# A change to a kernel

A Trainium2 kernel in raw Bass. Each change is traced through the code before it is run; then its result is given, and at the end why.

## The inputs

From the reference program:

~~~python
kernel_name = 'mk_lm_tower_d1_tok_ids768_r4_3e7bb3'
~~~

The reference program's inputs, by name, type and shape:

~~~text
x: int32 [64, 128]
fside_BSS_adj_cooc: float32 [64, 128, 128]
itok_BS_1_30519: int32 [64, 128]
fside_BSS_adj_het: float32 [64, 128, 128]
itok_BS_0_30521: int32 [64, 128]
fside_BSS_adj_isg: float32 [64, 128, 128]
itok_BS_1_30520: int32 [64, 128]
L0_tok_word_emb: float32 [30522, 192]
L0_tok_pos_emb: float32 [128, 192]
L0_tok_W_cooc: float32 [16, 192]
L0_tok_b_cooc: float32 [16]
L0_tok_W_het: float32 [16, 192]
L0_tok_b_het: float32 [16]
L0_tok_W_isg: float32 [16, 192]
L0_tok_b_isg: float32 [16]
L0_tok_W_proj: float32 [192, 240]
L0_tok_b_proj: float32 [192]
L0_tok_ln_gamma: float32 [192]
L0_tok_ln_beta: float32 [192]
L0_attn_w1: float32 [16, 3]
L0_attn_b1: float32 [16]
L0_attn_w2: float32 [16, 16]
L0_attn_b2: float32 [16]
L0_attn_w3: float32 [192, 16]
L0_attn_b3: float32 [192]
L0_attn_freq: float32 [16]
L0_attn_deltas_abs: float32 [192]
L0_attn_bias: float32 [192]
L0_ffn_Wr: float32 [8, 192]
L0_ffn_Wi: float32 [8, 768, 192]
L0_ffn_bi: float32 [8, 768]
L0_ffn_Wo: float32 [8, 192, 768]
L0_ffn_bo: float32 [8, 192]
~~~

## The kernel

This version passes the check below. Parts that the changes do not touch are left out, as marked.

~~~python
from contextlib import ExitStack
import concourse.bass as bass
from concourse import mybir
B, S, D = 64, 128, 192
V = 30522
GRAPHS, GD = 3, 16
E, F = 8, 768
D0 = 128
D1 = D - D0
PG = D1 + GRAPHS * GD
Q = 4
NQ = B // Q
FC = F // 128
WE = 2 * F + FC * D
BLOB = WE + FC + D
XROW = 2 * D + 4
TS = 256
NT = 2 * B * S // TS + E
NC = NT * TS // 128
CC = 8
NCH = D // CC
RING = 4
P8 = 2 * Q
KG = GRAPHS * Q
GRP = 4 * Q
XR = 4
W3 = 3
PICKS = 4
NFFT = 2 * S
EPS_TOK, EPS_LN = 1e-12, 1e-5
TWO_PI = 6.283185307179586
# ... lines 32 to 34 left out
MAGIC = 12582912.0
SPARE = TS
def tower(nc, t, out):
    fp32, bf16, i32, u32 = mybir.dt.float32, mybir.dt.bfloat16, mybir.dt.int32, mybir.dt.uint32
    ALU, ACT, AX = mybir.AluOpType, mybir.ActivationFunctionType, mybir.AxisListType
    ctx = ExitStack()
    with ctx:
        def sb(name, shape, dt=fp32):
            return ctx.enter_context(nc.sbuf_tensor(name, shape, dt))
        def sem(name):
            return ctx.enter_context(nc.semaphore(name))
        def repeat(ap, at, n):
            dims = [list(d) for d in ap.ap]
            dims.insert(at, [0, n])
            return bass.AP(tensor=ap.tensor, offset=ap.offset, ap=dims)
        def reverse(ap):
            dims = [list(d) for d in ap.ap]
            step, n = dims[-1]
            dims[-1] = [-step, n]
            return bass.AP(tensor=ap.tensor, offset=ap.offset + step * (n - 1), ap=dims)
        def after(eng, semaphore, value):
            if not isinstance(value, int) or value > 0:
                eng.wait_ge(semaphore, value)
        def steps(eng, n, body, first=1, last=0):
            for it in range(first):
                body(it)
            with eng.Fori(first, n - last) as it:
                body(it)
            for it in range(n - last, n):
                body(it)
        out_rows = out[0:B * S, :].rearrange("(b s) d -> b s d", s=S)
        kpad_d = nc.dram_tensor("kpad_d", (D, NFFT), fp32).ap()
        xtab_d = nc.dram_tensor("xtab_d", (B * S, XROW // 2), fp32).ap()
        blob_d = nc.dram_tensor("blob_d", (E, 128, BLOB), fp32).ap()
# ... lines 69 to 74 left out
        cst = sb("cst", [128, 128 + 128 + 256 + 128 + 1 + NC + 2 * B])
        mean_w = sb("mean_w", [128, 1])
        diag = sb("diag", [128, 2 * KG, 2 * KG])
        ids_i = sb("ids_i", [128, 1 + GRAPHS, B], i32)
# ... lines 79 to 86 left out
        wr = sb("wr", [128, 2, E])
        junk = sb("junk", [128, 1])
        filt = sb("filt", [128, 2, 4])
        small = sb("small", [16, 3 + 16 + 16 + D + 128])
# ... lines 91 to 93 left out
        adj_s = sb("adj_s", [128, 2, GRAPHS, Q, 128])
        grow_s = sb("grow_s", [2 * KG, D])
        gt_s = sb("gt_s", [128, 2, 2 * KG])
        xt0 = sb("xt0", [128, P8 * 128])
        xt1 = sb("xt1", [128, P8 * 128])
        ys = sb("ys", [128, P8, D])
        start = ys[:, :, :].rearrange("p b d -> p (b d)")
        pos, bproj = start[:, 0:D], start[:, D:2 * D]
        posT0, posT1 = start[:, 2 * D:2 * D + 128], start[0:D1, 2 * D + 128:2 * D + 256]
        dec = start[:, 2 * D + 256:2 * D + 512].rearrange("p (c t) -> p c t", c=2)
        sinb = start[0:16, 2 * D + 512:2 * D + 1152].rearrange("p (n t) -> p n t", n=5)
        stats = sb("stats", [128, GRP, 6])
        mv = sb("mv", [128, GRP, 2])
        rs = sb("rs", [128, 3, GRP])
        ln1 = sb("ln1", [128, P8])
        ln2 = sb("ln2", [128, 2, P8])
        ln3 = sb("ln3", [128, 2, B])
        Hs = sb("Hs", [128, B, D])
        U = sb("U", [128, D * B])
        Ut = U[:, :].rearrange("p (c b) -> p c b", b=B)
        wst = sb("wst", [128, WE])
        blob = sb("blob", [128, BLOB])
        xn = U[:, 0:2 * Q * D].rearrange("p (a q d) -> p a q d", a=2, q=Q)
        xrows = U[:, 2 * Q * D:2 * Q * D + XR * Q * XROW // 2]
        xrow_f = xrows.rearrange("p (a q x) -> p a q x", a=XR, q=Q)
        xrow = xrows.bitcast(bf16).rearrange("p (a q x) -> p a q x", a=XR, q=Q)
        old_adj = adj_s[:, :, :, :, :].rearrange("p a j q h -> p (a j q h)")
        xnT0 = old_adj[:, 0:2 * Q * 128].rearrange("p (a n) -> p a n", a=2)
        xnT1 = old_adj[0:D1, 2 * Q * 128:4 * Q * 128].rearrange("p (a n) -> p a n", a=2)
        lg = sb("lg", [128, Q, E])
        top = sb("top", [128, 2, Q, E])
        topi = sb("topi", [128, Q, E], u32)
        wsm = sb("wsm", [128, 2, 4, Q])
        e01 = sb("e01", [128, 2, B])
        rt = ev_g[:, :, :, :, :].rearrange("p a g q d -> p (a g q d)")
        toep = rt[:, 0:RING * CC * 128].rearrange("p (a c t) -> p a c t", a=RING, c=CC)
        at = [0]
        def carve(n):
            at[0] += n
            assert at[0] <= 2 * GRAPHS * Q * D
            return rt[:, at[0] - n:at[0]]
        oh = [carve(E * B).rearrange("p (e b) -> p e b", e=E) for _ in range(2)]
        sl = carve(E * B).rearrange("p (e b) -> p e b", e=E)
        run = carve(E * B).rearrange("p (e b) -> p e b", e=E)
        onesf = carve(B)
        ohb = sb("ohb", [128, E, B], bf16)
        cnt = carve(4 * E).rearrange("p (a e) -> p a e", a=4)
        slot = carve(2 * B).rearrange("p (b k) -> p b k", k=2)
        slq = carve(2 * B).rearrange("p (b k) -> p b k", k=2)
        slp = carve(2 * B).rearrange("p (b k) -> p b k", k=2)
        sloti = sb("sloti", [128, 3, B, 2], i32)
        cnti = sb("cnti", [128, 2, E], i32)
        row_k = sb("row_k", [128, NC])
        row_o = carve(NC)
        row_v = carve(2 * B).rearrange("p (b k) -> p b k", k=2)
        id_f = carve(NC)
        id_g = sb("id_g", [128, NC], i32)
        id_s = sb("id_s", [128, NC], i32)
        eidf = carve(NT * E).rearrange("p (t e) -> p t e", e=E)
        eidr = carve(NT)
        eid = sb("eid", [1, NT], i32)
        tp = wst[:, 0:2 * CC * 128].rearrange("p (a c t) -> p a c t", a=2, c=CC)
        hot_p = wst[:, 0:2 * PICKS * 128].rearrange("p (a r n) -> p a r n", a=2, r=PICKS)
# ... lines 157 to 160 left out
        def carve_h(n):
            at_h[0] += n
            assert at_h[0] <= D * B
            return flat[:, at_h[0] - n:at_h[0]]
# ... lines 165 to 174 left out
        bank = [ctx.enter_context(nc.psum_tensor(f"bank{i}", [128, 512], fp32)) for i in range(8)]
# ... lines 176 to 224 left out
        gap_ready = sem("gap_ready")
        exp_done = sem("exp_done")
        wts_done = sem("wts_done")
# ... lines 228 to 247 left out
        N_LOADS = 27
        @block.sync
        def _(sp):
            n = [0]
            def load(dst, src):
                n[0] += 1
                sp.dma_start(dst, src).then_inc(loaded, 16)
# ... lines 255 to 277 left out
            def load_adj(i, p):
                for j in range(GRAPHS):
                    sp.dma_start(adj_s[:, p, j, :, :],
                                 t["adj"][j][bass.ds(i * Q, Q), :, :].rearrange("b g h -> g b h")).then_inc(adj_in[p], 16)
# ... lines 282 to 291 left out
            def load_toep(c, s):
                src = bass.AP(tensor=kpad_d.tensor, offset=c * (CC * NFFT), ap=[[1, 128], [NFFT, CC], [1, 128]])
                sp.dma_start(toep[:, s, :, :], src).then_inc(toep_in[s], 16)
            sp.wait_ge(gvec, NQ)
            for s in range(RING):
                load_toep(s, s)
# ... lines 298 to 301 left out
            def store_rows(i, p):
                sp.dma_start(out_rows[bass.ds(i * Q, Q), :, :].rearrange("b s d -> s b d"),
                             Hs[:, bass.ds(i * Q, Q), :]).then_inc(h_out, 16)
                sp.wait_ge(wts_done, i + 1)
                sp.wait_ge(lo_done, i + 1)
                sp.dma_start(xtab_d[bass.ds(i * (Q * S), Q * S), :].rearrange("(b s) x -> s b x", s=S),
                             xrow_f[:, p, :, :]).then_inc(xrow_out[p], 16)
            sp.wait_ge(cast_done, 1)
            sp.dma_start(out[B * S:B * S + SPARE, :].rearrange("(a p) d -> p a d", a=2),
# ... lines 311 to 316 left out
            for p in range(XR):
                sp.wait_ge(xrow_out[p], 16 * (NQ // XR))
            sp.wait_ge(eid_done, 1)
            def expert(q):
                return sp.value_load(eid[0:1, bass.ds(q, 1)], min_val=0, max_val=E - 1)
            def load_w(e, w):
                sp.dma_start(wbuf[w], blob_d[bass.ds(e, 1), :, :].rearrange("e p x -> p (e x)")).then_inc(wb_in[w], 16)
            for w in range(W3):
                load_w(expert(w), w)
            with sp.Fori(1, NT // W3) as it:
                for w in range(W3):
# ... lines 328 to 332 left out
                    with sp.Else():
                        sp.sem_inc(wb_in[w], 16)
            sp.wait_ge(h_out, 16 * (NQ + 1))
            for h in range(2):
                sp.wait_ge(scat[h], 16 * NT)
        @block.gpsimd
        def _(pool):
# ... lines 340 to 359 left out
            def low(g, s):
                p = s % 2
                after(pool, xrow_out[s], 16 * g)
                pool.wait_ge(hi_done, XR * g + s + 1)
                nc.gpsimd.tensor_tensor(xrow[:, s, :, D:D + D1], xn[:, p, :, D0:D], xrow[:, s, :, D0:D], ALU.subtract)
                nc.gpsimd.tensor_tensor(xrow[:, s, :, D + D1:2 * D], xn[:, p, :, 0:D0], xrow[:, s, :, 0:D0], ALU.subtract).then_inc(lo_done, 1)
            def lows(g):
                for s in range(XR):
                    low(g, s)
            steps(pool, NQ // XR, lows)
            def fetch(q, w):
                pool.wait_ge(stage_done, q + 1)
                pool.sem_inc(pool_turn, 1)
                for h in range(2):
                    pool.indirect_dma_start(xg_f[:, w, h, :], None, xtab_d,
                                            bass.IndirectOffsetOnAxis(ap=gi[:, w, h:h + 1], axis=0)).then_inc(xg_in[w], 16)
            def add_rows(q, p):
                for h in range(2):
                    after(pool, scat[h], 16 * q)
                pool.wait_ge(yo_ready, q + 1)
                pool.sem_inc(pool_turn, 1)
                for h in range(2):
                    pool.indirect_dma_start(out, bass.IndirectOffsetOnAxis(ap=si[:, p, h:h + 1], axis=0), yo[:, p, h, :], None,
                                            compute_op=ALU.add).then_inc(scat[h], 16)
            for p in range(XR):
                pool.wait_ge(xrow_out[p], 16 * (NQ // XR))
            pool.wait_ge(w_out, 16 * E)
            fetch(0, 0)
            fetch(1, 1)
            pool.wait_ge(h_out, 16 * (NQ + 1))
            def tiles(it):
                for w in range(W3):
                    q = W3 * it + w
                    if not (isinstance(q, int) and q + 2 >= NT):
                        fetch(q + 2, (w + 2) % W3)
                    if not (isinstance(q, int) and q < 2):
                        add_rows(q - 2, (w + 1) % W3)
            steps(pool, NT // W3, tiles, last=1)
            for q in range(NT - 2, NT):
                add_rows(q, q % W3)
        @block.tensor
        def _(pe):
# ... lines 402 to 418 left out
            def quad(it, p):
                i = 2 * it + p
                pe.wait_ge(adj_in[p], 16 * GRAPHS * (it + 1))
                for j in range(GRAPHS):
                    for b in range(Q):
                        k = p * KG + j * Q + b
                        last = mm(bank[0][:, k:k + 1], adj_s[:, p, j, b, :], mean_w[:, :], start=True, stop=True)
                last.then_inc(colsum, 1)
                after(pe, xt_ready, i)
                pe.wait_ge(emb_in[p], 16 * Q * (it + 1))
                for b in range(Q):
# ... lines 430 to 440 left out
            def pair(it):
# ... lines 442 to 448 left out
                for j in range(GRAPHS):
                    for c, n in ((0, D0), (1, D1)):
                        g = gt_s[0:n, c, :].rearrange("p (a j b) -> p a j b", a=2, j=GRAPHS)[:, :, j, :]
                        last = mm(bank[3][D1:PG, 256:256 + P8], wg[0:n, c, j, :], g,
                                  start=j == 0 and c == 0, stop=j == GRAPHS - 1 and c == 1)
                last.then_inc(gfeat, 1)
                after(pe, proj_read, it)
                pe.wait_ge(xt_ready, 2 * it + 2)
                pe.wait_ge(gfeat_ready, it + 1)
                for b in range(P8):
                    ps = bank[4 + b // 2][:, (b % 2) * D:(b % 2 + 1) * D]
                    mm(ps, xt0[:, b * 128:(b + 1) * 128], wp0[:, :], start=True, stop=False)
                    last = mm(ps, xt1[0:PG, b * 128:(b + 1) * 128], wp1[:, :], start=False, stop=True)
                last.then_inc(proj, 1)
            steps(pe, NQ // 2, pair)
            pe.wait_ge(rows_done, NQ // 2)
            def chunk(it, s):
                c = it * RING + s
                pe.wait_ge(turned, c + 1)
                for k in range(CC):
                    n = 2 if k < CC - 1 else 1
                    last = mm(bank[6 + s % 2][:, k * B:(k + n) * B], tp[:, s % 2, k, :],
                              Ut[:, bass.ds(c * CC + k, n), :].rearrange("p c b -> p (c b)"), start=True, stop=True)
                last.then_inc(conv, 1)
            for s in range(RING):
                if s >= 2:
                    pe.wait_ge(conv_read, s - 1)
                chunk(0, s)
            with pe.Fori(1, NCH // RING) as it:
                for s in range(RING):
                    pe.wait_ge(conv_read, it * RING + s - 1)
                    chunk(it, s)
            def turn_quad(i, p):
                pe.wait_ge(ln_done, i + 1)
                after(pe, xnT_ready, i)
                for b in range(Q):
                    nc.tensor.transpose(bank[1][:, b * 128:(b + 1) * 128], xn[:, p, b, 0:D0], ident[:, :])
                    last = nc.tensor.transpose(bank[2][0:D1, b * 128:(b + 1) * 128], xn[:, p, b, D0:D], ident[:, :])
                last.then_inc(xn_t, 1)
            def score(i, p):
                pe.wait_ge(xnT_ready, i + 1)
                after(pe, gap_ready, i - 1)
                for b in range(Q):
                    ps = bank[3 + p][:, b * E:(b + 1) * E]
                    mm(ps, xnT0[:, p, b * 128:(b + 1) * 128], wr[:, 0, :], start=True, stop=False)
                    last = mm(ps, xnT1[:, p, b * 128:(b + 1) * 128], wr[0:D1, 1, :], start=False, stop=True)
                last.then_inc(logits, 1)
            turn_quad(0, 0)
            def routes(it):
                for p in range(2):
                    i = 2 * it + p
                    if not (isinstance(i, int) and i == NQ - 1):
                        turn_quad(i + 1, 1 - p)
                    score(i, p)
            steps(pe, NQ // 2, routes, last=1)
            pe.wait_ge(hot_ready, 1)
            hot = ohb[:, :, :].rearrange("p e b -> p (e b)")
            mm(bank[4][:, :], tri[:, :], hot, start=True, stop=True)
            mm(bank[5][:, :], ones_b[:, :], hot, start=True, stop=True).then_inc(ranks, 1)
            mm(bank[6][:, 0:NC], zero_f[:, 0, 0:128], iota_f[:, 0:NC], start=True, stop=False)
            with pe.Fori(0, B // PICKS) as it:
                for a in range(2):
                    pe.wait_ge(hots_ready, 2 * it + a + 1)
                    for r in range(PICKS):
                        last = mm(bank[6][:, 0:NC], hot_p[:, a, r, :], hot_q[:, a, r, :], start=False, stop=False)
                    last.then_inc(pick_used, 1)
            mm(bank[6][:, 0:NC], zero_f[:, 0, 0:128], iota_f[:, 0:NC], start=False, stop=True).then_inc(table, 1)
            pe.wait_ge(ids_done, 1)
            xT_ps = bank[0][:, :].bitcast(bf16)
            def views(p):
                w = wbuf[p]
                hi = w[:, 0:WE // 2].bitcast(bf16)
                lo = w[:, WE // 2:WE].bitcast(bf16)
                return hi, lo
            def turn_rows(it, w):
                pe.wait_ge(xg_in[w], 32 * (it + 1))
                for h in range(2):
                    for c in range(3):
                        last = nc.tensor.transpose(xT_ps[:, c * TS + h * 128:c * TS + h * 128 + 128],
                                                   xg[:, w, h, c * 128:(c + 1) * 128], identb[:, :])
                last.then_inc(xg_t, 1)
            def up_tile(it, w):
                q = W3 * it + w
                hi, lo = views(w)
                pe.wait_ge(xgT_ready, q + 1)
                pe.wait_ge(wb_in[w], 16 * (it + 1))
                x0, x1, x2 = (xgT[:, w, c, :] for c in range(3))
                for f in range(FC):
                    if f % 2 == 0:
                        after(pe, gelu, FC // 2 * (q - 1) + f // 2 + 1)
                    ps = bank[2 + f // 2][:, (f % 2) * TS:(f % 2 + 1) * TS]
                    a = slice(f * 128, (f + 1) * 128)
                    r = slice(F + f * 128, F + (f + 1) * 128)
                    mm(ps, hi[:, a], x0, start=True, stop=False)
                    mm(ps, hi[:, a], x2, start=False, stop=False)
                    mm(ps, lo[:, a], x0, start=False, stop=False)
                    mm(ps, hi[:, r], x1, start=False, stop=False)
                    last = mm(ps, lo[0:D1, r], x1[0:D1, :], start=False, stop=True)
                    if f % 2:
                        last.then_inc(up, 1)
            def down_tile(q, w):
                hi, lo = views(w)
                pe.wait_ge(hid, q + 1)
                after(pe, biased, q - W3 + 1)
                for h in range(2):
                    ps = bank[5 + w][:, h * D:(h + 1) * D]
                    for f in range(FC):
                        c = slice(2 * F + f * D, 2 * F + (f + 1) * D)
                        n = slice(h * 128, (h + 1) * 128)
                        mm(ps, hh[w][:, f, n], hi[:, c], start=f == 0, stop=False)
                        mm(ps, hh[w][:, f, n], lo[:, c], start=False, stop=False)
                        last = mm(ps, hl[w][:, f, n], hi[:, c], start=False, stop=f == FC - 1)
                last.then_inc(down, 1)
            turn_rows(0, 0)
            def tiles(it):
                for w in range(W3):
                    q = W3 * it + w
                    up_tile(it, w)
                    if not (isinstance(q, int) and q + 1 >= NT):
                        turn_rows(it + (w + 1) // W3, (w + 1) % W3)
                    if not (isinstance(q, int) and q == 0):
                        down_tile(q - 1, (w - 1) % W3)
            steps(pe, NT // W3, tiles, last=1)
            down_tile(NT - 1, (NT - 1) % W3)
        @block.scalar
        def _(act):
# ... lines 575 to 583 left out
            trow = cst[:, 512:640]
            f(dec[:, 0, :], trow, ACT.Exp, scale=filt[:, 0, 3:4])
            f(dec[0:D1, 1, :], trow[0:D1, :], ACT.Exp, scale=filt[0:D1, 1, 3:4]).then_inc(dec_done, 1)
            def quad(it, p):
                i = 2 * it + p
                act.wait_ge(colsum, i + 1)
                on_diag = bass.AP(tensor=diag, offset=p * KG * (2 * KG + 1), ap=[[4 * KG * KG, 128], [2 * KG + 1, KG]])
                f(on_diag, bank[0][:, p * KG:(p + 1) * KG], ACT.Copy).then_inc(diag_ready, 1)
                act.wait_ge(emb_t, i + 1)
                if p == 0:
                    after(act, proj, it)
                f(xt0[:, p * 512:(p + 1) * 512], bank[1][:, :], ACT.Copy)
                f(xt1[0:D1, p * 512:(p + 1) * 512], bank[2][0:D1, :], ACT.Copy).then_inc(xt_ready, 1)
            def graphs(it):
                act.wait_ge(gvec, 2 * it + 2)
                f(grow_s[:, :], bank[3][0:2 * KG, 0:D], ACT.Copy).then_inc(grow_ready, 1)
                act.wait_ge(gt, it + 1)
                f(gt_s[:, 0, :], bank[0][:, 32:32 + 2 * KG], ACT.Copy)
                f(gt_s[0:D1, 1, :], bank[0][0:D1, 64:64 + 2 * KG], ACT.Copy).then_inc(gt_ready, 1)
                act.wait_ge(gfeat, it + 1)
                f(xt1[D1:PG, :].rearrange("p (b s) -> p b s", b=P8), repeat(bank[3][D1:PG, 256:256 + P8], 2, 128), ACT.Relu,
                  bias=gbias[D1:PG, :]).then_inc(gfeat_ready, 1)
            def normal(it):
                act.wait_ge(ln_ready, it + 1)
                for b in range(P8):
                    last = f(Ut[:, :, bass.ds(it * P8 + b, 1)].rearrange("p c b -> p (c b)"),
                             Hs[:, bass.ds(it * P8 + b, 1), :].rearrange("p b d -> p (b d)"), ACT.Identity,
                             scale=ln2[:, 0, b:b + 1], bias=ln2[:, 1, b:b + 1])
                last.then_inc(rows_done, 1)
            def load_expert(e):
                act.dma_start(wst[:, :], t["wsrc"][bass.ds(e, 1), :, :].rearrange("e p x -> p (e x)")).then_inc(w_in, 16)
                act.dma_start(blob[:, WE:WE + FC], t["bi"][bass.ds(e, 1), :, :].rearrange("e p x -> p (e x)")).then_inc(w_in, 16)
                act.dma_start(blob[:, WE + FC:BLOB],
                              t["bo"][bass.ds(e, 1), :, :].rearrange("e o x -> o (e x)").to_broadcast([128, D])).then_inc(w_in, 16)
            def split_hi(e):
                act.wait_ge(w_in, 48 * (e + 1))
                f(blob[:, 0:WE // 2].bitcast(bf16), wst[:, :], ACT.Copy).then_inc(w_hi, 1)
            def store_expert(e):
                act.wait_ge(w_lo, e + 1)
                act.dma_start(blob_d[bass.ds(e, 1), :, :].rearrange("e p x -> p (e x)"), blob[:, :]).then_inc(w_out, 16)
            def pairs(it):
                first = isinstance(it, int)
                quad(it, 0)
                if not first:
                    split_hi(it - 1)
                quad(it, 1)
                graphs(it)
                if not first:
                    store_expert(it - 1)
                    normal(it - 1)
                    act.wait_ge(w_out, 16 * it)
                load_expert(it)
            steps(act, NQ // 2, pairs)
            split_hi(E - 1)
            normal(NQ // 2 - 1)
            store_expert(E - 1)
            def turn(it):
                for s in range(RING):
                    c = it * RING + s
                    act.wait_ge(toep_in[s], 16 * (it + 1))
                    after(act, conv, c - 1)
                    f(tp[:, s % 2, :, :], reverse(toep[:, s, :, :]), ACT.Copy).then_inc(turned, 1)
            steps(act, NCH // RING, turn)
            def row_parts(g, s):
                i, p = XR * g + s, s % 2
                after(act, xn_t, i - 1)
                after(act, lo_done, i - 1)
                for b in range(Q):
                    last = f(xn[:, p, b, :], Hs[:, bass.ds(i * Q + b, 1), :].rearrange("p b d -> p (b d)"), ACT.Identity,
                             scale=ln3[:, 0, bass.ds(i * Q + b, 1)], bias=ln3[:, 1, bass.ds(i * Q + b, 1)])
                last.then_inc(ln_done, 1)
                after(act, xrow_out[s], 16 * g)
                act.wait_ge(ln_done, i + 1)
                f(xrow[:, s, :, 0:D], xn[:, p, :, :], ACT.Copy).then_inc(hi_done, 1)
            def turned_parts(i, p):
                act.wait_ge(xn_t, i + 1)
                after(act, logits, i - 1)
                f(xnT0[:, p, :], bank[1][:, :], ACT.Copy)
                f(xnT1[:, p, :], bank[2][0:D1, :], ACT.Copy).then_inc(xnT_ready, 1)
            def gap_exp(i, p):
                act.wait_ge(gap_ready, i + 1)
                f(wsm[:, p, 1, :], wsm[:, p, 0, :], ACT.Exp).then_inc(exp_done, 1)
            act.wait_ge(moments_done, 1)
            row_parts(0, 0)
            act.wait_ge(moments_done, 2)
            def groups(g):
                for s in range(XR):
                    i = XR * g + s
                    if not (isinstance(i, int) and i == NQ - 1):
                        if s == XR - 1:
                            act.wait_ge(moments_done, g + 3)
                            row_parts(g + 1, 0)
                        else:
                            row_parts(g, s + 1)
                    turned_parts(i, s % 2)
                    if not (isinstance(i, int) and i == 0):
                        gap_exp(i - 1, (s + 1) % 2)
            steps(act, NQ // XR, groups, last=1)
            gap_exp(NQ - 1, 1)
            f(junk[:, :], wsm[:, 0, 0, 0:1], ACT.Gelu)
            act.wait_ge(h_out, 16 * (NQ + 1))
            def hidden(q, w):
                bi = wbuf[w][:, WE:WE + FC]
                for c in range(0, FC, 2):
                    act.wait_ge(up, FC // 2 * q + c // 2 + 1)
                    for d in (c, c + 1):
                        ps = bank[2 + c // 2][:, (d % 2) * TS:(d % 2 + 1) * TS]
                        f(hh[w][:, d, :], ps, ACT.Gelu, bias=bi[:, d:d + 1])
                        last = f(hf[w][:, d, :], ps, ACT.Gelu, bias=bi[:, d:d + 1])
                    last.then_inc(gelu, 1)
            def tiles(it):
                for w in range(W3):
                    q = W3 * it + w
                    after(act, down, q - W3 + 1)
                    hidden(q, w)
            steps(act, NT // W3, tiles)
        @block.vector
        def _(dve):
            v = nc.vector
            fence = dve.drain
            dve.wait_ge(loaded, 16 * N_LOADS)
            v.tensor_copy(ident[:, :], cst[:, 0:128])
            v.tensor_copy(identb[:, :], cst[:, 0:128])
            v.tensor_copy(tri[:, :], cst[:, 128:256])
            v.tensor_copy(iota_f[:, :], cst[:, 256:512])
            v.memset(diag[:, :, :], 0.0)
            v.memset(ones_b[:, :], 1.0)
            v.memset(zero_f[:, :, :], 0.0)
            v.memset(mean_w[:, :], 1.0 / 128)
            v.memset(kT[:, :, S:NFFT], 0.0)
            for j in range(GRAPHS):
                for k in range(GRAPHS):
                    if k != j:
                        v.memset(wg[:, :, j, k * GD:(k + 1) * GD], 0.0)
            v.tensor_scalar(filt[:, 0, 3:4], filt[:, 0, 0:1], -1.0, None, ALU.mult)
            v.tensor_scalar(filt[0:D1, 1, 3:4], filt[0:D1, 1, 0:1], -1.0, None, ALU.mult).then_inc(cast_done, 1)
            cols = small[:, 32 + D:35 + D]
            for n in range(2):
                dve.wait_ge(filt_step, n + 1)
                fence()
                v.tensor_scalar(sinb[:, 0, :], bank[0][0:16, n * 128:(n + 1) * 128], cols[:, n:n + 1], cols[:, 2:3], ALU.add, ALU.mult)
                fence()
                v.tensor_scalar(sinb[:, 1, :], sinb[:, 0, :], 1.0 / TWO_PI, MAGIC, ALU.mult, ALU.add)
                fence()
                v.tensor_scalar(sinb[:, 1, :], sinb[:, 1, :], MAGIC, None, ALU.subtract)
                src = sinb[:, 0, :]
                if n:
                    dve.wait_ge(filt_in, n)
                for c in (C1, C2, C3):
                    fence()
                    v.scalar_tensor_tensor(sinb[:, 2, :], sinb[:, 1, :], -c, src, ALU.mult, ALU.add)
                    src = sinb[:, 2, :]
                fence()
                v.tensor_scalar(sinb[:, 2, :], sinb[:, 2, :], 3.1415925, -3.1415925, ALU.min, ALU.max).then_inc(filt_arg, 1)
            dve.wait_ge(filt_step, 3)
            dve.wait_ge(dec_done, 1)
            for c, n in ((0, D0), (1, D1)):
                kk = kT[0:n, c, 0:S]
                v.tensor_scalar(kk, bank[0][0:n, 256 + 128 * c:384 + 128 * c], filt[0:n, c, 1:2], 1.0 / NFFT, ALU.add, ALU.mult)
                fence()
                v.tensor_tensor(kk, kk, dec[0:n, c, :], ALU.mult)
                fence()
                v.tensor_tensor(kT[0:n, c, S - 1:S], kT[0:n, c, S - 1:S], filt[0:n, c, 2:3], ALU.add).then_inc(kready, 1)
            dve.wait_ge(pos_t, 2)
            v.tensor_tensor(posb[:, :], bank[2][:, 0:D], bproj[:, :], ALU.add).then_inc(pos_done, 1)
            def rsqrt(n, out_ap, eps):
                y, t, x = rs[:, 0, 0:n], rs[:, 1, 0:n], rs[:, 2, 0:n]
                v.tensor_scalar(x, mv[:, 0:n, 1], eps, None, ALU.add)
                fence()
                v.tensor_scalar(y.bitcast(i32), x.bitcast(i32), 1, None, ALU.logical_shift_right)
                v.tensor_scalar(x, x, -0.5, None, ALU.mult)
                fence()
                v.tensor_scalar(y.bitcast(i32), y.bitcast(i32), -1.0, float(0x5F3759DF), ALU.mult, ALU.add)
                for step in range(3):
                    fence()
                    v.tensor_tensor(t, y, y, ALU.mult)
                    fence()
                    v.tensor_tensor(t, t, x, ALU.mult)
                    fence()
                    v.scalar_tensor_tensor(out_ap if step == 2 else y, t, 1.5, y, ALU.add, ALU.mult)
                fence()
            def aggregate(n):
                fence()
                for b in range(n):
                    v.bn_aggr(mv[:, b, :], stats[:, b, :])
                fence()
            def moments(n, src):
                for b in range(n):
                    v.bn_stats(stats[:, b, :], src(b))
                aggregate(n)
            def rows(it):
                dve.wait_ge(proj, it + 1)
                for h in range(P8 // 2):
                    last = v.tensor_tensor(ys[:, 2 * h:2 * h + 2, :], bank[4 + h][:, 0:2 * D].rearrange("p (b d) -> p b d", b=2),
                                           repeat(posb[:, :], 1, 2), ALU.add)
                last.then_inc(proj_read, 1)
                fence()
# ... lines 781 to 783 left out
                for b in range(P8):
                    v.scalar_tensor_tensor(ys[:, b, :], ys[:, b, :], mv[:, b, 0:1], gamma[:, :], ALU.subtract, ALU.mult)
                fence()
                for b in range(P8):
                    v.scalar_tensor_tensor(h(b), ys[:, b, :], ln1[:, b:b + 1], beta[:, :], ALU.mult, ALU.add)
                fence()
                moments(P8, h)
                after(dve, rows_done, it)
                rsqrt(P8, ln2[:, 0, :], EPS_LN)
                v.scalar_tensor_tensor(ln2[:, 1, :], mv[:, 0:P8, 0], -1.0, ln2[:, 0, :], ALU.mult, ALU.mult).then_inc(ln_ready, 1)
                fence()
            def split_lo(e):
                dve.wait_ge(w_hi, e + 1)
                v.tensor_tensor(blob[:, WE // 2:WE].bitcast(bf16), wst[:, :], blob[:, 0:WE // 2].bitcast(bf16), ALU.subtract).then_inc(w_lo, 1)
            def pairs(it):
                rows(it)
                split_lo(it)
            steps(dve, NQ // 2, pairs)
            def add_conv(it, s):
                c = it * RING + s
                dve.wait_ge(conv, c + 1)
                h = Hs[:, :, bass.ds(c * CC, CC)]
                v.tensor_tensor(h, h, bank[6 + s % 2][:, :].rearrange("p (c b) -> p b c", b=B), ALU.add).then_inc(conv_read, 1)
            fence()
            with dve.Fori(0, NCH // RING) as it:
                for s in range(RING):
                    add_conv(it, s)
            fence()
            def row_stats(first, places):
                for b in places:
                    v.bn_stats(stats[:, b, :], Hs[:, bass.ds(first + b, 1), :].rearrange("p b d -> p (b d)"))
            def scales(first, n):
                aggregate(n)
                at_g = bass.ds(first, n)
                rsqrt(n, ln3[:, 0, at_g], EPS_LN)
                v.scalar_tensor_tensor(ln3[:, 1, at_g], mv[:, 0:n, 0], -1.0, ln3[:, 0, at_g], ALU.mult, ALU.mult).then_inc(moments_done, 1)
                fence()
            def choices(i, p):
                dve.wait_ge(logits, i + 1)
                v.tensor_copy(lg[:, :, :], bank[3 + p][:, 0:Q * E].rearrange("p (b e) -> p b e", b=Q))
                fence()
                for b in range(Q):
                    v.max(top[:, p, b, :], lg[:, b, :])
                fence()
                v.tensor_tensor(wsm[:, p, 0, :], top[:, p, :, 1], top[:, p, :, 0], ALU.subtract).then_inc(gap_ready, 1)
                for b in range(Q):
                    v.max_index(topi[:, b, :], top[:, p, b, :], lg[:, b, :])
                fence()
                for k in range(2):
                    v.tensor_copy(e01[:, k, bass.ds(i * Q, Q)], topi[:, :, k])
            def shares(g, s):
                p = s % 2
                dve.wait_ge(exp_done, XR * g + s + 1)
                v.tensor_scalar(wsm[:, p, 2, :], wsm[:, p, 1, :], 1.0, None, ALU.add)
                fence()
                v.reciprocal(wsm[:, p, 3, :], wsm[:, p, 2, :])
                fence()
                after(dve, xrow_out[s], 16 * g)
                v.tensor_copy(xrow_f[:, s, :, D], wsm[:, p, 3, :])
                v.scalar_tensor_tensor(xrow_f[:, s, :, D + 1], wsm[:, p, 1, :], 1.0, wsm[:, p, 3, :], ALU.subtract, ALU.mult).then_inc(wts_done, 1)
            row_stats(0, range(Q))
            scales(0, Q)
            row_stats(Q, range(GRP - Q))
            scales(Q, GRP - Q)
            parts = [range(0, 5), range(5, 10), range(10, GRP)]
            def groups(g):
                for s in range(XR):
                    i = XR * g + s
                    choices(i, s % 2)
                    if s > 0:
                        shares(g, s - 1)
                    elif not isinstance(g, int) or g > 0:
                        shares(g - 1, XR - 1)
                    if s < 3 and not (isinstance(g, int) and g == NQ // XR - 1):
                        row_stats((g + 1) * GRP, parts[s])
                        if s == 2:
                            scales((g + 1) * GRP, GRP)
            steps(dve, NQ // XR, groups, last=1)
            shares(NQ // XR - 1, XR - 1)
            fence()
            iota_e = bass.AP(tensor=iota_f, offset=0, ap=[[256, 128], [1, E], [0, B]])
            for k in range(2):
                v.tensor_tensor(oh[k], iota_e, repeat(e01[:, k, :], 1, E), ALU.is_equal)
            v.memset(onesf, 1.0)
            fence()
            v.tensor_tensor(ohb[:, :, :], oh[0], oh[1], ALU.add).then_inc(hot_ready, 1)
            dve.wait_ge(ranks, 1)
            tot = bank[5][:, :].rearrange("p (e b) -> p e b", e=E)
            for e in range(E):
                v.tensor_tensor_scan(run[:, e, :], onesf, tot[:, e, :], 0.0, ALU.mult, ALU.add)
            fence()
            v.tensor_copy(cnt[:, 0, :], run[:, :, B - 1])
            fence()
            v.tensor_scalar(cnt[:, 0, :], cnt[:, 0, :], float(TS - 1), None, ALU.add)
            fence()
            v.tensor_copy(cnti[:, 0, :], cnt[:, 0, :])
            fence()
            v.tensor_scalar(cnti[:, 1, :], cnti[:, 0, :], 8, None, ALU.logical_shift_right)
            fence()
            v.tensor_copy(cnt[:, 1, :], cnti[:, 1, :])
            fence()
            v.tensor_tensor_scan(cnt[:, 2, :], onesf[:, 0:E], cnt[:, 1, :], 0.0, ALU.mult, ALU.add)
            fence()
            iota_t = bass.AP(tensor=iota_f, offset=0, ap=[[256, 128], [1, NT], [0, E]])
            v.tensor_tensor(eidf, iota_t, repeat(cnt[:, 2, :], 1, NT), ALU.is_ge)
            fence()
            v.tensor_reduce(eidr, eidf, AX.X, ALU.add)
            fence()
            v.tensor_scalar(eid[:, :], eidr[0:1, :], float(E - 1), None, ALU.min).then_inc(eid_done, 1)
            v.tensor_tensor(cnt[:, 3, :], cnt[:, 2, :], cnt[:, 1, :], ALU.subtract)
            v.tensor_tensor(sl, run, tot, ALU.subtract)
            fence()
            v.tensor_tensor(sl, sl, bank[4][:, :].rearrange("p (e b) -> p e b", e=E), ALU.add)
            v.tensor_scalar(cnt[:, 3, :], cnt[:, 3, :], float(TS), None, ALU.mult)
            fence()
            v.tensor_tensor(sl, sl, repeat(cnt[:, 3, :], 2, B), ALU.add)
            fence()
            for k in range(2):
                v.tensor_tensor(oh[k], oh[k], sl, ALU.mult)
            fence()
            for k in range(2):
                v.tensor_reduce(slot[:, :, k], oh[k].rearrange("p e b -> p b e"), AX.X, ALU.add)
            v.tensor_copy(row_v, cst[:, 641 + NC:641 + NC + 2 * B].rearrange("p (b k) -> p b k", k=2))
            fence()
            v.tensor_copy(sloti[:, 0, :, :], slot)
            fence()
            v.tensor_scalar(sloti[:, 1, :, :], sloti[:, 0, :, :], 7, None, ALU.logical_shift_right)
            v.tensor_scalar(sloti[:, 2, :, :], sloti[:, 0, :, :], 127, None, ALU.bitwise_and)
            fence()
            v.tensor_copy(slq, sloti[:, 1, :, :])
            v.tensor_copy(slp, sloti[:, 2, :, :])
            fence()
            def hots(it):
                for a in range(2):
                    n = 2 * it + a
                    after(dve, pick_used, n - 1)
                    rows_of = slp[:, bass.ds(n * (PICKS // 2), PICKS // 2), :].rearrange("p b k -> p (b k)")
                    v.tensor_tensor(hot_p[:, a, :, :], repeat(iota_f[:, 0:128], 1, PICKS),
                                    rows_of.unsqueeze(2).to_broadcast([128, PICKS, 128]), ALU.is_equal)
                    for r in range(PICKS):
                        b, k = bass.ds(n * (PICKS // 2) + r // 2, 1), r % 2
                        last = v.tensor_scalar(hot_q[:, a, r, :], iota_f[:, 0:NC], slq[:, b, k], row_v[:, b, k], ALU.is_equal, ALU.mult)
                    last.then_inc(hots_ready, 1)
            steps(dve, B // PICKS, hots)
            dve.wait_ge(table, 1)
            v.tensor_scalar(row_o, bank[6][:, 0:NC], 0.5, None, ALU.is_lt)
            v.tensor_scalar(row_k[:, :], bank[6][:, 0:NC], B * S + 0.5, None, ALU.is_gt)
            v.tensor_scalar(id_f, bank[6][:, 0:NC], 1.0, None, ALU.subtract)
            fence()
            v.scalar_tensor_tensor(id_f, row_k[:, :], -float(B * S), id_f, ALU.mult, ALU.add)
            fence()
            v.tensor_scalar(id_g[:, :], id_f, 0.0, None, ALU.max)
            v.tensor_tensor(row_o, row_o, cst[:, 641:641 + NC], ALU.mult)
            fence()
            v.tensor_tensor(id_s[:, :], id_f, row_o, ALU.add)
            fence()
            dve.sem_inc(ids_done, 1)
            def stage_tile(q, w):
                v.tensor_copy(gi[:, w, :], id_g[:, bass.ds(2 * q, 2)]).then_inc(stage_done, 1)
            def transposed(q, w):
                dve.wait_ge(xg_t, q + 1)
                v.tensor_copy(xgT[:, w, :, :], bank[0][:, :].bitcast(bf16)[:, 0:3 * TS].rearrange("p (c n) -> p c n", c=3)).then_inc(xgT_ready, 1)
            def weights(q, w):
                for h in range(2):
                    v.scalar_tensor_tensor(wk[:, w, h:h + 1], xg_f[:, w, h, D + 1:D + 2], row_k[:, bass.ds(2 * q + h, 1)],
                                           xg_f[:, w, h, D:D + 1], ALU.mult, ALU.add)
            def split_hidden(q, w, blocks):
                for c in blocks:
                    dve.wait_ge(gelu, FC // 2 * q + c // 2 + 1)
                    last = v.tensor_tensor(hl[w][:, c:c + 2, :], hf[w][:, c:c + 2, :], hh[w][:, c:c + 2, :], ALU.subtract)
                return last
            def bias_out(q, w):
                for h in range(2):
                    after(dve, scat[h], 16 * (q - W3 + 1))
                dve.wait_ge(down, q + 1)
                v.tensor_copy(si[:, w, :], id_s[:, bass.ds(2 * q, 2)])
                v.tensor_tensor(yo[:, w, :, :], bank[5 + w][:, 0:2 * D].rearrange("p (h d) -> p h d", h=2),
                                repeat(wbuf[w][:, WE + FC:BLOB], 1, 2), ALU.add).then_inc(biased, 1)
                fence()
                for h in range(2):
                    last = v.tensor_scalar(yo[:, w, h, :], yo[:, w, h, :], wk[:, w, h:h + 1], None, ALU.mult)
                last.then_inc(yo_ready, 1)
            dve.wait_ge(h_out, 16 * (NQ + 1))
            stage_tile(0, 0)
            stage_tile(1, 1)
# ... lines 969 to 984 left out
def kernel(**inputs):
# ... lines 986 to 989 left out
    L = "L0_tok_"
# ... lines 991 to 994 left out
    cst = np.concatenate([np.eye(128, dtype=np.float32), (r[:, None] < r[None, :]).astype(np.float32),
                          np.tile(np.arange(256, dtype=np.float32), (128, 1)), np.tile(t[::-1], (128, 1)), r[:, None],
# ... lines 997 to 1021 left out
    for name, x in arrays.items():
        feeds[f"in_{name}"] = np.ascontiguousarray(x)
        handles[name] = nc.dram_tensor(f"in_{name}", x.shape, mybir.dt.from_np(x.dtype), kind="ExternalInput").ap()
    handles["adj"] = [handles[f"adj{j}"] for j in range(GRAPHS)]
    out = nc.dram_tensor("out_0", (B * S + SPARE, D), mybir.dt.float32, kind="ExternalOutput").ap()
# ... lines 1027 to 1030 left out
~~~

## The check

Each version is built for the chip and then run in the instruction-level simulator with its race detector on. The run must end, and the outputs must be finite and agree with the reference within bounds. A version can fail by a data race, a semaphore race, a deadlock, NaN or inf, wrong values, a read of memory that it has not written, or a refusal by the build. The simulator fills memory that was never written with NaN and refuses most reads of bytes that still belong to an earlier tile. The race detector takes semaphore waits and drains, with what follows from them, as order. Queue order serves between TensorE's matmuls and transposes, except in the row-tile case below; on another engine it does not order a compute instruction's write after an earlier compute instruction's read, whatever the distance. It also counts as data races, when nothing orders them, two engines on one PSUM bank and 32-partition quadrant, reads included; two matmuls from different row tiles of one tiling mode into one bank and quadrant; and two Pool instructions in which different Q7 cores both read or both write the same 16 partitions, the cores being counted from each operand's start partition. A wait on an engine's compute instruction covers its earlier compute instructions. Most reads of SBUF or PSUM bytes last written under another tensor's name are refused, padding included.

## Change 1, to the kernel above

~~~diff
--- before.py
+++ after.py
@@ -121,9 +121,9 @@
         xnT0 = old_adj[:, 0:2 * Q * 128].rearrange("p (a n) -> p a n", a=2)
         xnT1 = old_adj[0:D1, 2 * Q * 128:4 * Q * 128].rearrange("p (a n) -> p a n", a=2)
         lg = sb("lg", [128, Q, E])
-        top = sb("top", [128, 2, Q, E])
+        top = sb("top", [128, Q, E])
         topi = sb("topi", [128, Q, E], u32)
-        wsm = sb("wsm", [128, 2, 4, Q])
+        wsm = sb("wsm", [128, XR, 4, Q])
         e01 = sb("e01", [128, 2, B])
         rt = ev_g[:, :, :, :, :].rearrange("p a g q d -> p (a g q d)")
         toep = rt[:, 0:RING * CC * 128].rearrange("p (a c t) -> p a c t", a=RING, c=CC)
@@ -485,22 +485,23 @@
                     nc.tensor.transpose(bank[1][:, b * 128:(b + 1) * 128], xn[:, p, b, 0:D0], ident[:, :])
                     last = nc.tensor.transpose(bank[2][0:D1, b * 128:(b + 1) * 128], xn[:, p, b, D0:D], ident[:, :])
                 last.then_inc(xn_t, 1)
-            def score(i, p):
+            def score(i, s):
+                p = s % 2
                 pe.wait_ge(xnT_ready, i + 1)
-                after(pe, gap_ready, i - 1)
+                after(pe, gap_ready, i - XR + 1)
                 for b in range(Q):
-                    ps = bank[3 + p][:, b * E:(b + 1) * E]
+                    ps = bank[3 + s][:, b * E:(b + 1) * E]
                     mm(ps, xnT0[:, p, b * 128:(b + 1) * 128], wr[:, 0, :], start=True, stop=False)
                     last = mm(ps, xnT1[:, p, b * 128:(b + 1) * 128], wr[0:D1, 1, :], start=False, stop=True)
                 last.then_inc(logits, 1)
             turn_quad(0, 0)
-            def routes(it):
-                for p in range(2):
-                    i = 2 * it + p
+            def routes(g):
+                for s in range(XR):
+                    i = XR * g + s
                     if not (isinstance(i, int) and i == NQ - 1):
-                        turn_quad(i + 1, 1 - p)
-                    score(i, p)
-            steps(pe, NQ // 2, routes, last=1)
+                        turn_quad(i + 1, (s + 1) % 2)
+                    score(i, s)
+            steps(pe, NQ // XR, routes, last=1)
             pe.wait_ge(hot_ready, 1)
             hot = ohb[:, :, :].rearrange("p e b -> p (e b)")
             mm(bank[4][:, :], tri[:, :], hot, start=True, stop=True)
@@ -660,9 +661,9 @@
                 after(act, logits, i - 1)
                 f(xnT0[:, p, :], bank[1][:, :], ACT.Copy)
                 f(xnT1[:, p, :], bank[2][0:D1, :], ACT.Copy).then_inc(xnT_ready, 1)
-            def gap_exp(i, p):
+            def gap_exp(i, s):
                 act.wait_ge(gap_ready, i + 1)
-                f(wsm[:, p, 1, :], wsm[:, p, 0, :], ACT.Exp).then_inc(exp_done, 1)
+                f(wsm[:, s, 1, :], wsm[:, s, 0, :], ACT.Exp).then_inc(exp_done, 1)
             act.wait_ge(moments_done, 1)
             row_parts(0, 0)
             act.wait_ge(moments_done, 2)
@@ -676,11 +677,12 @@
                         else:
                             row_parts(g, s + 1)
                     turned_parts(i, s % 2)
-                    if not (isinstance(i, int) and i == 0):
-                        gap_exp(i - 1, (s + 1) % 2)
+                    if not (isinstance(i, int) and i < 2):
+                        gap_exp(i - 2, (s + 2) % XR)
             steps(act, NQ // XR, groups, last=1)
-            gap_exp(NQ - 1, 1)
-            f(junk[:, :], wsm[:, 0, 0, 0:1], ACT.Gelu)
+            for i in range(NQ - 2, NQ):
+                gap_exp(i, i % XR)
+            f(junk[:, :], wsm[:, XR - 1, 1, 0:1], ACT.Gelu)
             act.wait_ge(h_out, 16 * (NQ + 1))
             def hidden(q, w):
                 bi = wbuf[w][:, WE:WE + FC]
@@ -818,48 +820,48 @@
                 rsqrt(n, ln3[:, 0, at_g], EPS_LN)
                 v.scalar_tensor_tensor(ln3[:, 1, at_g], mv[:, 0:n, 0], -1.0, ln3[:, 0, at_g], ALU.mult, ALU.mult).then_inc(moments_done, 1)
                 fence()
-            def choices(i, p):
+            def choices(i, s):
                 dve.wait_ge(logits, i + 1)
-                v.tensor_copy(lg[:, :, :], bank[3 + p][:, 0:Q * E].rearrange("p (b e) -> p b e", b=Q))
+                v.tensor_copy(lg[:, :, :], bank[3 + s][:, 0:Q * E].rearrange("p (b e) -> p b e", b=Q))
                 fence()
                 for b in range(Q):
-                    v.max(top[:, p, b, :], lg[:, b, :])
-                fence()
-                v.tensor_tensor(wsm[:, p, 0, :], top[:, p, :, 1], top[:, p, :, 0], ALU.subtract).then_inc(gap_ready, 1)
+                    v.max(top[:, b, :], lg[:, b, :])
+                fence()
+                v.tensor_tensor(wsm[:, s, 0, :], top[:, :, 1], top[:, :, 0], ALU.subtract).then_inc(gap_ready, 1)
                 for b in range(Q):
-                    v.max_index(topi[:, b, :], top[:, p, b, :], lg[:, b, :])
+                    v.max_index(topi[:, b, :], top[:, b, :], lg[:, b, :])
                 fence()
                 for k in range(2):
                     v.tensor_copy(e01[:, k, bass.ds(i * Q, Q)], topi[:, :, k])
             def shares(g, s):
-                p = s % 2
                 dve.wait_ge(exp_done, XR * g + s + 1)
-                v.tensor_scalar(wsm[:, p, 2, :], wsm[:, p, 1, :], 1.0, None, ALU.add)
-                fence()
-                v.reciprocal(wsm[:, p, 3, :], wsm[:, p, 2, :])
+                v.tensor_scalar(wsm[:, s, 2, :], wsm[:, s, 1, :], 1.0, None, ALU.add)
+                fence()
+                v.reciprocal(wsm[:, s, 3, :], wsm[:, s, 2, :])
                 fence()
                 after(dve, xrow_out[s], 16 * g)
-                v.tensor_copy(xrow_f[:, s, :, D], wsm[:, p, 3, :])
-                v.scalar_tensor_tensor(xrow_f[:, s, :, D + 1], wsm[:, p, 1, :], 1.0, wsm[:, p, 3, :], ALU.subtract, ALU.mult).then_inc(wts_done, 1)
+                v.tensor_copy(xrow_f[:, s, :, D], wsm[:, s, 3, :])
+                v.scalar_tensor_tensor(xrow_f[:, s, :, D + 1], wsm[:, s, 1, :], 1.0, wsm[:, s, 3, :], ALU.subtract, ALU.mult).then_inc(wts_done, 1)
             row_stats(0, range(Q))
             scales(0, Q)
             row_stats(Q, range(GRP - Q))
             scales(Q, GRP - Q)
-            parts = [range(0, 5), range(5, 10), range(10, GRP)]
+            parts = [range(0, GRP // 2), range(GRP // 2, GRP)]
             def groups(g):
                 for s in range(XR):
                     i = XR * g + s
-                    choices(i, s % 2)
-                    if s > 0:
-                        shares(g, s - 1)
+                    choices(i, s)
+                    if s >= 2:
+                        shares(g, s - 2)
                     elif not isinstance(g, int) or g > 0:
-                        shares(g - 1, XR - 1)
-                    if s < 3 and not (isinstance(g, int) and g == NQ // XR - 1):
+                        shares(g - 1, s + 2)
+                    if s < 2 and not (isinstance(g, int) and g == NQ // XR - 1):
                         row_stats((g + 1) * GRP, parts[s])
-                        if s == 2:
+                        if s == 1:
                             scales((g + 1) * GRP, GRP)
             steps(dve, NQ // XR, groups, last=1)
-            shares(NQ // XR - 1, XR - 1)
+            for s in range(XR - 2, XR):
+                shares(NQ // XR - 1, s)
             fence()
             iota_e = bass.AP(tensor=iota_f, offset=0, ap=[[256, 128], [1, E], [0, B]])
             for k in range(2):
~~~

### Trace

1. The diff, in order.
- `top` loses its leading 2; `wsm` goes from 2 slots to XR = 4.
- `score(i, s)` writes `bank[3 + s]` (banks 3 to 6, formerly 3 and 4) and waits for `gap_ready` at i - 3. `routes` runs in groups of four.
- `gap_exp` uses slot s of `wsm` and lags two steps instead of one. Two tail calls follow the loop.
- The `junk` Gelu reads `wsm[:, XR - 1, 1, 0:1]` instead of `wsm[:, 0, 0, 0:1]`.
- `choices` uses the single `top`, slot s of `wsm` and `bank[3 + s]`. `shares` uses slot s and lags two steps. `parts` has two halves, and `scales` runs at s = 1.

2. Space. `top` was 2·4·8·4 = 256 bytes per partition and becomes 128. `wsm` was 2·4·4·4 = 128 and becomes 256. The sum is unchanged.

3. Is single `top` overwritten while still read? `choices(i+1)` writes it with `v.max(top[:, b, :], lg[:, b, :])`. Its readers in `choices(i)` are the subtract and `max_index`, both followed by a `fence()` before the `e01` copies, and another fence follows the new `lg` copy. `topi` is read by the `e01` copies of trip i, and the fence after the `lg` copy of trip i+1 precedes its next `max_index`. Both hazards close on drains.

4. Banks 3 to 6 on reuse. Trip 4 writes bank 3 after `gap_ready` ≥ 1, which `choices(0)` gives after copying bank 3. Trip 9 (s = 1) waits for 6, so `choices(5)` has read bank 4. Trip 15 waits for 12, so `choices(11)` has read bank 6. While VectorE reads one bank, TensorE writes another, so no bank conflict arises; the Trainium skill's page on PSUM makes same-bank, same-quadrant access by two engines an error.

5. First use of banks 4, 5 and 6. Banks 4 and 5 held projections read in `rows`; bank 6 held convolution output read in `add_conv`. The chain is: `add_conv`, fence, `row_stats`, `scales` raising `moments_done`, `row_parts(0, 0)` raising `ln_done`, then `turn_quad(0, 0)` waiting on it. Every earlier VectorE read therefore precedes `score(0, 0)`. Afterwards, TensorE writes banks 4, 5 and 6 for the ranks only after `hot_ready`, which comes after the last `choices`. Nothing remains open here.

6. Slots of `wsm`. `choices(4)` writes `wsm[:, 0, 0, :]`, last read by `gap_exp(0, 0)`. VectorE ran `shares(0, 0)` at step 2 and waited there for `exp_done` ≥ 1, so that read is over. `gap_exp(4, 0)` writes `wsm[:, 0, 1, :]`, last read by `shares(0, 0)`. It waits for `gap_ready` ≥ 5, raised by `choices(4)`, which lies behind step 2 with drains between. Inside `shares` both dependent steps have fences. At s = 0 the lagged call is `gap_exp(4g - 2, 2)`, and (4g - 2) mod 4 = 2, so the indices agree. VectorE's `shares(g - 1, s + 2)` gives slots 2 and 3 for s = 0 and 1, which also agrees.

7. Can the longer lag deadlock? ScalarE at step i calls `row_parts` for i+1, which needs the xtab store of i-3, hence `wts_done` = i-2, hence `shares` of i-3. VectorE does that at its step i-1, after `choices(i-1)`. It needs `exp_done` ≥ i-2, given by `gap_exp(i-3)` at ScalarE step i-1, and it needs logits i, resting on `turned_parts(i-1)` at ScalarE step i-1. All of these precede step i. Trip i = 3: `row_parts(1, 0)` needs the store of trip 0, `shares(0, 0)` at VectorE step 2, and `gap_exp(0, 0)` at ScalarE step 2. The omitted part of the sync loop is not visible, but the printed `store_rows` waits fit. The chain is acyclic.

8. Statistics. `parts` gives 0..7 at s = 0 and 8..15 at s = 1, covering GRP = 16, then `scales` raises `moments_done` to 3 in group 0. ScalarE asks for g + 3 = 3 at s = 3 of group 0. VectorE step 1 needs only logits 2, and in later groups `exp_done` for trip 4g-1, which ScalarE gives at its step 4g+1. In the last group (g = 3) the guard skips the statistics, and ScalarE's i = 15 skips `row_parts`. The counts meet. `stats` and `mv` are reused only after the fence closing `scales`.

9. The tail on ScalarE. After the loop come `gap_exp(14, 2)` and `gap_exp(15, 3)`. The last does `f(wsm[:, s, 1, :], wsm[:, s, 0, :], ACT.Exp).then_inc(exp_done, 1)` with s = 3, so it writes `wsm[:, 3, 1, 0:4]`. The very next instruction is `f(junk[:, :], wsm[:, XR - 1, 1, 0:1], ACT.Gelu)`, which reads `wsm[:, 3, 1, 0]`. Is anything between them? No wait on `exp_done`, no drain; the following wait on `h_out` comes after the read.

10. Does the queue order this? The Trainium skill's VectorE page reports a same-engine read after write coming back stale without a semaphore, and gives a ScalarE result feeding the next op's `scale` as a case. The kernel itself takes care of it on ScalarE: `row_parts` places `act.wait_ge(ln_done, i + 1)` between its own write of `xn` and the copy that reads `xn`. That also shows `f`, whose definition is not printed, is not relied on to drain. The old operand `wsm[:, 0, 0, 0:1]` was written by VectorE in `choices(14, 0)`, and `gap_exp`'s `gap_ready` wait covered it. The new operand moved onto bytes that ScalarE itself wrote one instruction earlier.

11. Consequence. `junk` feeds no output in the printed lines, so values stay right, but the race detector looks at accesses, not at their use. The write and read overlap on 4 bytes in each of 128 partitions, unordered on every schedule.

12. Weighing. Bank rotation, slot rotation, lag and statistics all close. The one fault met is the unordered read after write in the Gelu warm-up, certain wherever the detector holds ScalarE's queue order insufficient, as the kernel's own waits suggest. The forecast is a data race on `wsm`.

Verdict before the run: it fails with a data race (chance of passing: 10 in 100).

### Result

The version failed with a data race.

~~~text
RaceCondition: Single-core race (core 0)
READ(wsm) without proper synchronization with prior op WRITE(wsm) which is Activation instruction #342, but this READ is only synchronized with Activation instructions through #339.
Prior Instruction I-3346 : ACT Activation wait:S[gap_ready]>=16 out=[dt.float32@wsm_set+52:[[64, 128], [1, 4]]] in=[dt.float32@wsm_set+48:[[64, 128], [1, 4]], 0, 1, 0] func=ActivationFunctionType.Exp  update:S[exp_done]++1
Current Instruction I-3347 : ACT Activation out=[dt.float32@junk_set:[[1, 128], [1, 1]]] in=[dt.float32@wsm_set+52:[[64, 128], [1, 1]], 0, 1, 0] func=ActivationFunctionType.Gelu 
~~~

## Trying a fix

Step 9 of the trace already found this: I-3346 is `gap_exp(15, 3)`, writing `wsm` at byte 52 (slot 3, row 1) after `gap_ready` >= 16; I-3347, the `junk` Gelu, reads those bytes. ScalarE has not waited for its own Exp; `exp_done` at NQ supplies that order.

~~~diff
--- before.py
+++ after.py
@@ -683,4 +683,5 @@
             for i in range(NQ - 2, NQ):
                 gap_exp(i, i % XR)
+            act.wait_ge(exp_done, NQ)
             f(junk[:, :], wsm[:, XR - 1, 1, 0:1], ACT.Gelu)
             act.wait_ge(h_out, 16 * (NQ + 1))
~~~

Each of the 16 `gap_exp` calls raises `exp_done` once, so the count NQ is reached only by the last Exp, and the Gelu then reads finished bytes. The wait rests only on earlier ScalarE work, so it adds no cycle, and it uses no space. `shares` only waits on this semaphore and never lowers it. The remaining risk is a second race hidden behind this late one; the bank and slot reuses recounted from the printed lines are ordered, which makes that unlikely. Chance of passing: 92 in 100.

The patched version passed the check.

The run confirms that one wait ends the race and that no second fault lay behind it in the check; it was not run on a chip. The patch cures the fault and keeps the whole change, giving up only the overlap of the Gelu with the end of the last Exp. "at byte 52" is wrong: `wsm_set+52` counts fp32 elements, so the bytes start at 208. The operand is another place to mend: `wsm[:, XR - 1, 0, 0:1]` was written by VectorE in `choices(15, 3)`, and the wait on `gap_ready` in `gap_exp(15, 3)` covers it (not run).

## Why change 1 failed

The deciding rule, from the message and the check's text, is that ScalarE queue order does not order a read after an earlier write; a wait or a drain has to. Before the change the operand was `wsm[:, 0, 0, 0:1]`, written by VectorE and covered by the wait on `gap_ready`.

On a chip the read could be stale: the Trainium skill's VectorE page measured stale same-engine reads, a ScalarE accumulator feeding the next `scale` among them. In the printed lines nothing reads `junk`, so the outputs would not suffer (not run).

The trace in hindsight. Steps 9 and 10 decided it, and both hold.

Step 5 is false in one label, "TensorE writes banks 4, 5 and 6 for the ranks": ranks use banks 4 and 5, while bank 6 receives the `table` matmuls; its ordering by `hot_ready` still holds.

Step 7 leaned on a left-out part of the sync loop, and step 10 inferred `f`'s behaviour unseen. The patched version adds only a wait before the Gelu, so the doubts about bank rotation, slot rotation, lag deadlock and statistics are settled for the simulator.

To carry over. When a change moves the operand of an instruction, check which engine last wrote those bytes. If it is the same engine, and not TensorE, a wait that covers the write or a drain must stand between the two, even when the result is unused.
